# A change to a kernel

A Trainium2 kernel in raw Bass. Each change is traced through the code before it is run; then its result is given, and at the end why.

## The inputs

The reference program's inputs, by name, type and shape:

~~~text
x: float32 [8, 256, 256]
cond_1024: float32 [8, 256]
ctx_1024: float32 [8, 256, 256]
L0_xcond_q_mu: float32 [1, 1, 256]
L0_xcond_q_logsig: float32 [1, 1, 256]
L0_xcond_lnkv_g: float32 [256]
L0_xcond_lnkv_b: float32 [256]
L0_xcond_lnq_g: float32 [256]
L0_xcond_lnq_b: float32 [256]
L0_xcond_lnm_g: float32 [256]
L0_xcond_lnm_b: float32 [256]
L0_xcond_lnp_g: float32 [256]
L0_xcond_lnp_b: float32 [256]
L0_xcond_wk: float32 [256, 256]
L0_xcond_bk: float32 [256]
L0_xcond_wv: float32 [256, 256]
L0_xcond_bv: float32 [256]
L0_xcond_wq: float32 [256, 256]
L0_xcond_bq: float32 [256]
L0_xcond_wu: float32 [256, 256]
L0_xcond_bu: float32 [256]
L0_xcond_w1: float32 [256, 256]
L0_xcond_b1: float32 [256]
L0_xcond_w2: float32 [256, 256]
L0_xcond_b2: float32 [256]
L0_ffn_W_fc: float32 [1024, 256]
L0_ffn_ln_w: float32 [1024]
L0_ffn_ln_b: float32 [1024]
L0_ffn_W_proj: float32 [256, 1024]
~~~

## The kernel

This version passes the check below. Parts that the changes do not touch are left out, as marked.

~~~python
from contextlib import ExitStack
import concourse.bass as bass
from concourse import mybir
F32 = mybir.dt.float32
F16 = mybir.dt.float16
ALU = mybir.AluOpType
ACT = mybir.ActivationFunctionType
AX = mybir.AxisListType
B, N, K, D, H = 8, 256, 256, 256, 1024
ROUNDS = 3
P = 128
C2 = D // P
J2 = N // P
HT = H // P
HALF = 512
LOGIT_SCALE = float(D) ** 0.5
EPS_ATTN = 1e-8
LN_EPS = 1e-5
EPS_TERNARY = 1e-6
STEPS = 2 * B
LEAD = 7
WARM_UP = 11
SUM_STEP = 5
CHUNK = 2 * H * D // P // (ROUNDS - 1) // B
RING = 2
LOW, APPLY = (3, 2), (5, 3)
Q_STATS, Q_APPLY = 3, 2
STAT_SLOTS = 4 * 2 + 3 * B
COL = {name: C2 * i for i, name in enumerate(
    ["lnkv_g", "lnkv_b", "lnq_g", "lnm_g", "lnm_b", "bk", "bv", "b1"])}
COL_LNB = C2 * len(COL)
NCOL = COL_LNB + HT
ROW = {name: D * i for i, name in enumerate(["bu", "q_mu", "q_logsig", "lnp_g", "lnp_b", "b2"])}
ROWS_EARLY = 3 * D
ROW_LNW = D * len(ROW)
ROW_COND = ROW_LNW + H
NROW = ROW_COND + B * D
def build(nc, x, ctx_in, w_nat, w_tr, w_fc_t, w_proj_t, cols, rows, out):
    with ExitStack() as stack:
        def sb(name, shape, dt=F32):
            return stack.enter_context(nc.sbuf_tensor(name, [P] + shape, dt))
        def sem(name):
            return stack.enter_context(nc.semaphore(name))
        ps_t = [stack.enter_context(nc.psum_tensor(f"ps_t{i}", [P, HALF], F32)) for i in range(2)]
        ps_mid = [stack.enter_context(nc.psum_tensor(f"ps_mid{i}", [P, HALF], F32)) for i in range(2)]
        ps_low = [stack.enter_context(nc.psum_tensor(f"ps_low{i}", [P, 2, HALF], F32)) for i in range(2)]
        X = sb("X", [B, J2, D])
        S = sb("S", [B, J2, D])
        Y = sb("Y", [B, J2, D])
        XH = sb("XH", [B, J2, D])
        KT = sb("KT", [B, C2, N])
        V = sb("V", [B, J2, D + 2])
        XT = sb("XT", [2, C2, K])
        PR = sb("PR", [4, J2, K])
        GT = sb("GT", [4, C2, K])
        wn = sb("wn", [5, C2, D])
        wt = sb("wt", [3, C2, D])
        Wkq = sb("Wkq", [C2, D])
        Wvu = sb("Wvu", [C2, D])
        wf = sb("wf", [2 * H * D // P])
        w3 = sb("w3", [2 * H * D // P], F16)
        below = sb("below", [2, CHUNK])
        colv = sb("colv", [NCOL])
        rowv = sb("rowv", [NROW])
        vbias = sb("vbias", [J2, D])
        lnb_out = sb("lnb_out", [J2, D])
        ident = sb("ident", [P])
        ones = sb("ones", [P])
        bcol = sb("bcol", [C2, P])
        lnbh = sb("lnbh", [HT], F16)
        lnbl = sb("lnbl", [HT], F16)
        lnb_row = sb("lnb_row", [D])
        ckv = sb("ckv", [4, 1])
        kgain = sb("kgain", [C2])
        kbias = sb("kbias", [C2])
        b1fold = sb("b1fold", [C2])
        absum = sb("absum", [2])
        thr = sb("thr", [2, 2])
        nmax = sb("nmax", [B, J2])
        rsum = sb("rsum", [B, J2])
        rinv = sb("rinv", [B, J2])
        cinv = sb("cinv", [B, J2, 1])
        mhalf = sb("mhalf", [J2])
        cond_row = rowv[:, ROW_COND:].rearrange("p (b d) -> p b d", b=B)
        def row(name):
            return rowv[:, ROW[name]:ROW[name] + D]
        def col(name, c):
            return colv[:, COL[name] + c:COL[name] + c + 1]
        WK, WV, WU, W1, W2 = range(5)
        TK, TQ, TV = range(3)
        W1g = wt[:, TK]
        WfT = w3[:, 0:C2 * H].rearrange("p (c h) -> p c h", c=C2)
        WpT = w3[:, C2 * H:].rearrange("p (t d) -> p t d", t=HT)
        Gf = KT[:, :, :, :].rearrange("p b c n -> p (b c n)")[:, 0:2 * H].rearrange("p (r h) -> p r h", r=2)
        GC = KT[:, :, :, :].rearrange("p b c n -> p (b c n)")[:, 2 * H:4 * H].rearrange("p (r h) -> p r h", r=2)
        XR = PR[:, 0:2]
        vf = V[:, :, :, :].rearrange("p b j d -> p (b j d)")
        def halves(at, n):
            return vf[:, at:at + n // 2].bitcast(F16)
# ... lines 100 to 104 left out
        XTl = halves(C2 * N, 2 * C2 * N).rearrange("p (u c k) -> p u c k", u=2, c=C2)
        GTh = halves(2 * C2 * N, 2 * HT * P).rearrange("p (r t k) -> p r t k", r=2, t=HT)
        GTl = halves(2 * C2 * N + HT * P, 2 * HT * P).rearrange("p (r t k) -> p r t k", r=2, t=HT)
        ctx_in_sem = [sem(f"ctx_in{u}") for u in range(2)]
        x_in_sem = [sem(f"x_in{u}") for u in range(2)]
        cols_in = sem("cols_in")
        bu_in = sem("bu_in")
        rows_in = sem("rows_in")
        wkq_in = sem("wkq_in")
        wk_in = sem("wk_in")
        wvu_in = sem("wvu_in")
        mlp_in = sem("mlp_in")
        ffn_in = sem("ffn_in")
        stored = sem("stored")
        consts = sem("consts")
        stats_set = sem("stats_set")
        c_ready = sem("c_ready")
        w_prod = sem("w_prod")
        w_fold = sem("w_fold")
        cv_spread = sem("cv_spread")
        sig_ready = sem("sig_ready")
        xc_ready = sem("xc_ready")
        xq_ready = sem("xq_ready")
        xm_ready = sem("xm_ready")
        xf_ready = sem("xf_ready")
        x_scaled = sem("x_scaled")
        x_unit = sem("x_unit")
        y_half = sem("y_half")
        p_gained = sem("p_gained")
# ... lines 134 to 187 left out
        lnc, lnx = Norm("lnc", 2, xc_ready, 1), Norm("lnx", 2, x_unit, 1)
# ... lines 189 to 193 left out
        def flat(t, b):
            return t[:, b].rearrange("p j d -> p (j d)")
        def early(n):
            return isinstance(n, int) and n < 2
        def pairs(eng, step, start=0, lo=1, hi=B // 2 - 1):
            for b in range(start, 2 * lo):
                step(b, b % 2, b, None)
            with eng.Fori(lo, hi) as i:
                for u in range(2):
                    step(2 * i + u, u, None, None)
            for b in range(2 * hi, B):
                step(b, b % 2, None, b)
        def in_rounds(step):
            for s in range(LEAD):
                step(0, s, False)
            for t in range(ROUNDS - 1):
                for s in range(LEAD, STEPS + LEAD):
                    step(t, s, False)
            for s in range(LEAD, STEPS + LEAD):
                step(ROUNDS - 1, s, True)
        def item(t, s, lag, last):
            i = s - lag
            if i < 0 or (last and i >= STEPS):
                return None
            return t + (i // STEPS), (i // B) % 2, i % B
        def ring(t, half, b):
            return t * STEPS + (B + half * B + b)
        T_FFN = B + ROUNDS * STEPS
        FFN_STEP = STEPS
        def bn_rows(dve, ln, at, tiles):
            dve.sem_inc(dve_held, 1)
            for j in range(J2):
                dve.bn_stats(ln.st[:, at, j, 0:6], tiles[:, j]).then_inc(ln.stats_done, 1)
        def bn_sum(dve, ln, n, at):
            if ln.slots == 2 and not early(n):
                dve.wait_ge(ln.coef, n + (ln.base - 1))
            dve.wait_ge(ln.stats_done, J2 * n + J2)
            dve.sem_inc(dve_held, 1)
            for j in range(J2):
                dve.bn_aggr(ln.mv[:, at, j], ln.st[:, at, j]).then_inc(ln.moments, 1)
        def ln_coef(pool, ln, n, at, shift=True):
            if ln.slots == 2 and not early(n):
                pool.wait_ge(ln.used, n * ln.per_item + (ln.base - ln.per_item))
            pool.wait_ge(ln.moments, J2 * n + J2)
            if not shift:
                pool.tensor_tensor(ln.ab[:, at, 0], ln.mv[:, at, :, 1], mhalf[:], ALU.pow).then_inc(ln.coef, 1)
                return
            pool.tensor_tensor(ln.ab[:, at, 0], ln.mv[:, at, :, 1], mhalf[:], ALU.pow).then_inc(ln.chain, 1)
            pool.tensor_scalar(ln.nm[:, at], ln.mv[:, at, :, 0], -1.0, 0.0, ALU.mult, ALU.add).then_inc(ln.chain, 1)
            pool.wait_ge(ln.chain, n * 2 + 2)
            pool.tensor_tensor(ln.ab[:, at, 1], ln.nm[:, at], ln.ab[:, at, 0], ALU.mult).then_inc(ln.coef, 1)
        def ln_apply(act, ln, n, at, src, dst, ready):
            act.wait_ge(ln.coef, n + (1 + ln.base))
            for j in range(J2):
                last = act.activation(dst[:, j], src[:, j], ACT.Identity,
                                      bias=ln.ab[:, at, 1, j:j + 1], scale=ln.ab[:, at, 0, j:j + 1])
            last.then_inc(ready, 1)
        def centre_gain(dve, ln, n, at, src, dst, gain, done):
            dve.wait_ge(ln.moments, J2 * n + J2)
            for j in range(J2):
                dve.scalar_tensor_tensor(out=dst[:, j], in0=src[:, j], scalar=ln.mv[:, at, j, 0:1], in1=gain,
                                         op0=ALU.subtract, op1=ALU.mult).then_inc(done, 1)
        def blocks_t(pe, dst, src):
            for c in range(C2):
                for j in range(J2):
                    last = pe.transpose(dst[:, c * K + j * P:c * K + (j + 1) * P],
                                        src[:, j, c * P:(c + 1) * P], ident[:])
            last.then_inc(t_ready, 1)
        def product(pe, dst, lhs_t, rhs, n=D):
            for m in range(2):
                for c in range(2):
                    last = pe.matmul(dst(m), lhs_t[:, c, m * P:(m + 1) * P], rhs[:, c, 0:n],
                                     start=(c == 0), stop=(c == 1))
            return last
        def staged(t, s, lags, last):
            found = [item(t, s, lag, last) for lag in lags]
            return [it for half, it in enumerate(found) if it and it[1] == half]
        def side(ps):
            return lambda m: ps[:, m * D:(m + 1) * D]
        def copy_xt(act, s, u):
            act.wait_ge(t_ready, s + 1)
            act.wait_ge(mid_ready, s + 1)
            act.activation(XT[:, u].rearrange("p c k -> p (c k)"), ps_t[u][:], ACT.Copy).then_inc(t_copied, 1)
        FOLD_CK, FOLD_CV, FOLD_K, FOLD_V, FOLD_ALL = 3, 8, 10, 12, 15
        TERN_ALL = (ROUNDS - 1) * B
        block = stack.enter_context(nc.Block())
        @block.sync
        def _(sp):
            def load(dst, src, s, b):
                if b >= 2:
                    sp.wait_ge(s[b % 2], 16 * (b // 2))
                sp.dma_start(flat(dst, b), src[b]).then_inc(s[b % 2], 16)
            load(S, c_v, ctx_in_sem, 0)
            load(S, c_v, ctx_in_sem, 1)
            sp.wait_ge(wk_in, 16)
            for b in range(B):
                load(X, x_v, x_in_sem, b)
                if b + 2 < B:
                    load(S, c_v, ctx_in_sem, b + 2)
            sp.dma_start(wn[:, W1:W2 + 1].rearrange("p w c d -> p w (c d)"),
                         w_nat[3:5].rearrange("w p n -> p w n")).then_inc(mlp_in, 16)
            sp.dma_start(rowv[:, ROWS_EARLY:], rows[ROWS_EARLY:].rearrange("(a n) -> a n", a=1)
                         .broadcast_to([P, NROW - ROWS_EARLY])).then_inc(rows_in, 16)
            sp.dma_start(wf[:, 0:C2 * H], w_fc_t).then_inc(ffn_in, 16)
            sp.dma_start(wf[:, C2 * H:], w_proj_t).then_inc(ffn_in, 16)
            with sp.Fori(0, B) as b:
                sp.wait_ge(o_done, 2 * b + 2)
                sp.dma_start(o_v[b], flat(X, b)).then_inc(stored, 16)
            sp.wait_ge(stored, 16 * B)
        @block.gpsimd
        def _(pool):
            pool.memset(ident[:], 0.0).then_inc(consts, 1)
            pool.memset(ones[:], 1.0).then_inc(consts, 1)
            pool.memset(mhalf[:], -0.5).then_inc(consts, 1)
            pool.memset(V[:, :, :, D:D + 1], 1.0).then_inc(consts, 1)
            pool.wait_ge(consts, 1)
            pool.affine_select(out=ident[:], in_=ident[:], compare_op=ALU.not_equal, fill=1.0, base=0,
                               pattern=[[-1, P]], channel_multiplier=1).then_inc(consts, 1)
            pool.wait_ge(consts, 5)
            pool.sem_inc(lni.coef, RING)
            def prologue(b, u, first, last):
                if last is None:
                    ln_coef(pool, lnc, b + 2, u)
                if first is None:
                    ln_coef(pool, lni, b - 2, u)
                if last is None or last < B - 1:
                    ln_coef(pool, lnx, b + 1, 1 - u, shift=False)
                pool.wait_ge(x_unit, b + 1)
                pool.sem_inc(pool_held, 1)
                pool.tensor_tensor(Y[:, b, 1], XH[:, b, 1], row("q_mu"), ALU.add).then_inc(y_ready, J2)
            ln_coef(pool, lnc, 0, 0)
            ln_coef(pool, lnc, 1, 1)
            ln_coef(pool, lnx, 0, 0, shift=False)
            pairs(pool, prologue)
            def rstd_g(r, rt):
# ... lines 329 to 332 left out
                pool.tensor_scalar(grstd[:, rt, 0:1], qsum[:, rt, 0:1], qsum[:, rt, 1:2], H * LN_EPS,
                                   ALU.add, ALU.add).then_inc(g_chain, 1)
                pool.wait_ge(g_chain, 2 * r + 1)
                pool.tensor_tensor(grstd[:, rt, 1:2], grstd[:, rt, 0:1], mhalf[:, 0:1], ALU.pow).then_inc(g_chain, 1)
# ... lines 337 to 340 left out
            def ffn(b, u, rt, last=None):
                if rt == 0:
                    rstd_g(2 * b - 1, 1)
                else:
                    if last is None:
                        ln_coef(pool, lnf, b + 2, u, shift=False)
                    rstd_g(2 * b, 0)
                    pool.wait_ge(xf_ready, 2 * b + 2)
                    pool.sem_inc(pool_held, 1)
                    pool.tensor_tensor(flat(X, b), flat(X, b), lnb_out[:].rearrange("p j d -> p (j d)"),
                                       ALU.add).then_inc(x1_shifted, 1)
            def into_ffn(s):
                if s == FFN_STEP + 1:
                    pool.wait_ge(lnb_copied, 3)
                    ffn(0, 0, 1)
            def norm_coefs(t, s, last):
                for r, half, b in staged(t, s, LOW, last):
                    ln_coef(pool, lnp if half else lnm, r * B + b, b, shift=not half)
            def rounds(t, s, last):
                if s == 2 and t == 0 and not last:
                    pool.wait_ge(rows_in, 16)
                    for b in range(B):
                        pool.tensor_tensor(cond_row[:, b], cond_row[:, b], row("b2"), ALU.add).then_inc(c_ready, 1)
                    pool.wait_ge(c_ready, B)
                if t == 0 and not last and s < 2:
# ... lines 366 to 390 left out
                if it := item(t, s, 5, last):
                    r, half, b = it
                    if half == 0:
                        pool.wait_ge(xm_ready, r * B + (b + 1))
                        for j in range(J2):
                            pool.tensor_tensor(S[:, b, j], S[:, b, j], cond_row[:, b], ALU.add)\
                                .then_inc(s_shifted, 1)
                if last:
                    into_ffn(s)
            in_rounds(rounds)
            def both(b, u, first, last):
                ffn(b, u, 0, last)
                ffn(b, u, 1, last)
            pairs(pool, both, start=1)
            rstd_g(2 * B - 1, 1)
        @block.scalar
        def _(act):
            def load(dst, src, s):
                act.dma_start(dst, src).then_inc(s, 16)
            load(wt[:, TK:TQ + 1].rearrange("p w c d -> p w (c d)"), w_tr[0:2].rearrange("w p n -> p w n"), wkq_in)
            load(colv[:], cols, cols_in)
            load(wn[:, WK].rearrange("p c d -> p (c d)"), w_nat[0], wk_in)
            load(wn[:, WV:WU + 1].rearrange("p w c d -> p w (c d)"), w_nat[1:3].rearrange("w p n -> p w n"), wvu_in)
            load(wt[:, TV].rearrange("p c d -> p (c d)"), w_tr[2], wvu_in)
            load(rowv[:, 0:ROWS_EARLY], rows[0:ROWS_EARLY].rearrange("(a n) -> a n", a=1)
                 .broadcast_to([P, ROWS_EARLY]), bu_in)
            act.sem_inc(t_copied, RING)
            act.sem_inc(mid_read, 2 * RING)
            act.sem_inc(xq_ready, RING)
            ln_apply(act, lnc, 0, 0, S[:, 0], XR[:, 0], xc_ready)
            act.wait_ge(bu_in, 16)
            act.activation(row("q_logsig"), row("q_logsig"), ACT.Exp).then_inc(sig_ready, 1)
            copy_xt(act, 0, 0)
            ln_apply(act, lnc, 1, 1, S[:, 1], XR[:, 1], xc_ready)
            def prologue(b, u, first, last):
                if last is None or last < B - 1:
                    copy_xt(act, b + 1, 1 - u)
                if last is None:
                    ln_apply(act, lnc, b + 2, u, S[:, b + 2], XR[:, u], xc_ready)
                act.wait_ge(lnx.coef, b + 1)
                act.wait_ge(x_scaled, J2 * b + J2)
                act.activation(XH[:, b, 1], XH[:, b, 1], ACT.Copy, scale=lnx.ab[:, u, 0, 1:2]).then_inc(x_unit, 1)
                if first is None:
                    ln_apply(act, lni, b - 2, u, Y[:, b - 2], XH[:, b - 2], xq_ready)
                act.wait_ge(w_fold, FOLD_K)
                act.wait_ge(mid_ready, b + (1 + RING))
                for c in range(C2):
                    act.activation(KT[:, b, c], ps_mid[u][:, c * N:(c + 1) * N], ACT.Identity,
                                   bias=kbias[:, c:c + 1], scale=kgain[:, c:c + 1]).then_inc(mid_read, 1)
            pairs(act, prologue)
            def copy_high(b, u):
                act.wait_ge(t_ready, b + (T_FFN + 1))
                if not early(b):
                    act.wait_ge(f1_ready, 4 * b - 4)
                act.activation(XTh[:, u].rearrange("p c k -> p (c k)"), ps_t[0][:], ACT.Copy).then_inc(xth_ready, 1)
            def gelu_half(r, rt, h):
                act.wait_ge(f1_ready, 2 * r + (h + 1))
                if not early(r):
                    act.wait_ge(gc_done, 2 * r - 2)
                act.activation(Gf[:, rt, h * HALF:(h + 1) * HALF], ps_mid[h][:], ACT.Gelu,
                               accum_out=gsum[:, rt, h:h + 1]).then_inc(gelu_done, 1)
            def square_half(r, rt, h):
                act.wait_ge(gneg_ready, r + 1)
                if not early(r):
                    act.wait_ge(grstd_ready, r - 1)
                act.activation(flat(XH, 2 * rt + h), Gf[:, rt, h * HALF:(h + 1) * HALF], ACT.Square, bias=gneg[:, rt:rt + 1],
                               accum_out=qsum[:, rt, h:h + 1]).then_inc(sq_done, 1)
            def high_half(r, rt, h):
                act.wait_ge(tg_ready, 2 * r + (h + 1))
                if not early(r):
                    act.wait_ge(o_ready, r - 1)
                act.activation(GTh[:, rt, 4 * h:4 * h + 4].rearrange("p t k -> p (t k)"), ps_low[rt][:, h],
                               ACT.Copy).then_inc(gth_ready, 1)
            def ffn(b, u, rt, last=None):
                r = 2 * b + rt
                gelu_half(r, rt, 0)
                gelu_half(r, rt, 1)
                if not (isinstance(r, int) and r == 0):
                    high_half(r - 1, 1 - rt, 0)
                    high_half(r - 1, 1 - rt, 1)
                square_half(r, rt, 0)
                square_half(r, rt, 1)
                if rt == 0 and (last is None or last < B - 1):
                    copy_high(b + 1, 1 - u)
            def into_ffn(s):
                if s == STEPS - 1:
                    copy_high(0, 0)
                if s in (FFN_STEP, FFN_STEP + 1):
                    ffn(0, 0, s - FFN_STEP)
            def apply_norms(t, s, last):
                for r, half, b in staged(t, s, APPLY, last):
                    if half == 0:
                        ln_apply(act, lnm, r * B + b, b, S[:, b], XH[:, b], xm_ready)
                    else:
                        act.wait_ge(lnp.coef, r * B + (b + 1))
                        act.wait_ge(p_gained, r * (J2 * B) + (J2 * b + J2))
                        for j in range(J2):
                            act.activation(XH[:, b, j], XH[:, b, j], ACT.Copy, scale=lnp.ab[:, b, 0, j:j + 1])\
                                .then_inc(p_scaled, 1)
# ... lines 490 to 529 left out
            def both(b, u, first, last):
                ffn(b, u, 0, last)
                ffn(b, u, 1, last)
# ... lines 533 to 536 left out
        def _(dve):
# ... lines 538 to 541 left out
            def rows_c(b, u):
                dve.wait_ge(ctx_in_sem[u], 8 * b + (16 - 8 * u))
                bn_rows(dve, lnc, u, S[:, b])
            def rows_x(b, u):
                dve.wait_ge(x_in_sem[u], 8 * b + (16 - 8 * u))
                bn_rows(dve, lnx, u, X[:, b])
            def rows_y(b, u):
                dve.wait_ge(y_half, b + 1)
                dve.wait_ge(y_ready, J2 * b + J2)
                bn_rows(dve, lni, u, Y[:, b])
            for b in range(2):
                rows_c(b, b)
                bn_sum(dve, lnc, b, b)
            dve.wait_ge(cols_in, 16)
            dve.wait_ge(w_prod, 1)
            for c in range(C2):
                dve.tensor_scalar(Wkq[:, c], ps_mid[0][:, c * D:(c + 1) * D], col("lnkv_g", c), None,
                                  ALU.mult).then_inc(w_fold, 1)
            dve.wait_ge(w_prod, 2)
            dve.tensor_tensor(ckv[:, 0:2, 0], ps_low[0][:, 0, 0:2], colv[:, COL["bk"]:COL["bk"] + 2],
                              ALU.add).then_inc(w_fold, 1)
            for c in range(C2):
                dve.tensor_scalar(kgain[:, c:c + 1], col("lnq_g", c), LOGIT_SCALE, None, ALU.mult).then_inc(w_fold, 1)
            dve.wait_ge(w_prod, 3)
            for c in range(C2):
                dve.tensor_scalar(Wvu[:, c], ps_mid[1][:, c * D:(c + 1) * D], col("lnkv_g", c), None,
                                  ALU.mult).then_inc(w_fold, 1)
            dve.wait_ge(w_prod, 4)
            dve.tensor_tensor(ckv[:, 2:4, 0], ps_low[0][:, 1, 0:2], colv[:, COL["bv"]:COL["bv"] + 2],
                              ALU.add).then_inc(w_fold, 1)
            dve.wait_ge(w_fold, FOLD_CV)
            dve.wait_ge(consts, 5)
            for c in range(C2):
                dve.tensor_scalar(bcol[:, c], ones[:], ckv[:, 2 + c], None, ALU.mult).then_inc(cv_spread, 1)
            dve.wait_ge(w_prod, 5)
            for c in range(C2):
                dve.tensor_scalar(kbias[:, c:c + 1], ps_low[1][:, 0, c:c + 1], col("lnq_g", c), LOGIT_SCALE,
                                  ALU.mult, ALU.mult).then_inc(w_fold, 1)
            rows_x(0, 0)
            bn_sum(dve, lnx, 0, 0)
            dve.wait_ge(bu_in, 16)
            dve.wait_ge(w_prod, 6)
            for j in range(J2):
                dve.tensor_tensor(vbias[:, j], ps_low[1][:, 1, 0:D], row("bu"), ALU.add).then_inc(w_fold, 1)
            dve.wait_ge(sig_ready, 1)
            def prologue(b, u, first, last):
                if last is None:
                    rows_c(b + 2, u)
                if first is None:
                    rows_y(b - 2, u)
                if last is None:
                    bn_sum(dve, lnc, b + 2, u)
                if last is None or last < B - 1:
                    rows_x(b + 1, 1 - u)
                if first is None:
                    bn_sum(dve, lni, b - 2, u)
                centre_gain(dve, lnx, b, u, X[:, b], XH[:, b], row("q_logsig"), x_scaled)
                if last is None or last < B - 1:
                    bn_sum(dve, lnx, b + 1, 1 - u)
                dve.wait_ge(low_ready, b + 1)
                if isinstance(b, int) and b == 0:
                    dve.wait_ge(w_fold, FOLD_V)
                dve.tensor_tensor(V[:, b, :, 0:D], ps_low[u][:, 0].rearrange("p (j d) -> p j d", j=J2), vbias[:],
                                  ALU.add).then_inc(low_read, 2)
                dve.wait_ge(lnx.coef, b + 1)
                dve.wait_ge(x_scaled, J2 * b + J2)
                dve.scalar_tensor_tensor(out=Y[:, b, 0], in0=XH[:, b, 0], scalar=lnx.ab[:, u, 0, 0:1],
                                         in1=row("q_mu"), op0=ALU.mult, op1=ALU.add).then_inc(y_half, 1)
            pairs(dve, prologue)
            def w1_fold():
                dve.wait_ge(mlp_in, 16)
                for c in range(C2):
                    dve.tensor_scalar(W1g[:, c], wn[:, W1, c], col("lnm_g", c), None, ALU.mult).then_inc(w_fold, 1)
                dve.wait_ge(w_prod, 7)
                dve.tensor_tensor(b1fold[:], ps_low[0][:, 1, 0:2], colv[:, COL["b1"]:COL["b1"] + 2],
                                  ALU.add).then_inc(w_fold, 1)
                dve.tensor_copy(lnbh[:], colv[:, COL_LNB:COL_LNB + HT]).then_inc(lnb_parts, 1)
                dve.wait_ge(lnb_parts, 1)
                dve.tensor_tensor(lnbl[:], colv[:, COL_LNB:COL_LNB + HT], lnbh[:], ALU.subtract).then_inc(lnb_parts, 1)
            def stats_f(b, u):
                dve.wait_ge(x1_ready, J2 * b + J2)
                bn_rows(dve, lnf, u, X[:, b])
                bn_sum(dve, lnf, b, u)
            def apply_f(b, u):
                dve.wait_ge(lnf.coef, b + 1)
                if not early(b):
                    dve.wait_ge(t_ready, b + (T_FFN - 1))
                for j in range(J2):
                    dve.tensor_scalar(XR[:, u, j], X[:, b, j], lnf.mv[:, u, j, 0:1], lnf.ab[:, u, 0, j:j + 1],
                                      ALU.subtract, ALU.mult).then_inc(xf_ready, 1)
            def low_parts(b, u):
                dve.wait_ge(xth_ready, b + 1)
                if not early(b):
                    dve.wait_ge(f1_ready, 4 * b - 4)
                dve.tensor_tensor(XTl[:, u].rearrange("p c k -> p (c k)"), ps_t[0][:],
                                  XTh[:, u].rearrange("p c k -> p (c k)"), ALU.subtract).then_inc(xtl_ready, 1)
            def centre(r, rt):
# ... lines 639 to 641 left out
                dve.tensor_scalar(gneg[:, rt:rt + 1], gsum[:, rt, 0:1], gsum[:, rt, 1:2], -1.0 / H,
                                  ALU.add, ALU.mult).then_inc(gneg_ready, 1)
                if not early(r):
                    dve.wait_ge(tg_ready, 2 * r - 2)
                dve.wait_ge(gneg_ready, r + 1)
                for h in range(2):
                    dve.scalar_tensor_tensor(out=GC[:, rt, h * HALF:(h + 1) * HALF],
                                             in0=Gf[:, rt, h * HALF:(h + 1) * HALF], scalar=gneg[:, rt:rt + 1],
                                             in1=rowv[:, ROW_LNW + h * HALF:ROW_LNW + (h + 1) * HALF],
                                             op0=ALU.add, op1=ALU.mult).then_inc(gc_done, 1)
            def low_half(r, rt, h):
                dve.wait_ge(gth_ready, 2 * r + (h + 1))
                if not early(r):
                    dve.wait_ge(o_ready, r - 1)
                dve.tensor_tensor(GTl[:, rt, 4 * h:4 * h + 4].rearrange("p t k -> p (t k)"), ps_low[rt][:, h],
                                  GTh[:, rt, 4 * h:4 * h + 4].rearrange("p t k -> p (t k)"), ALU.subtract)\
                   .then_inc(gtl_ready, 1)
            def result(b, r, rt, ps=ps_t[1]):
                dve.wait_ge(o_ready, r + 1)
                dve.wait_ge(grstd_ready, r + 1)
                dve.wait_ge(x1_shifted, b + 1)
                dve.scalar_tensor_tensor(out=X[:, b, rt], in0=ps[:, 0:D], scalar=grstd[:, rt, 2:3],
                                         in1=X[:, b, rt], op0=ALU.mult, op1=ALU.add).then_inc(o_done, 1)
            def ffn(b, u, rt, last=None):
                r = 2 * b + rt
# ... lines 667 to 679 left out
            def into_ffn(s):
                for b in range(2 * (s - LEAD), min(2 * (s - LEAD) + 2, B)):
                    for j in range(J2):
                        dve.tensor_tensor(X[:, b, j], X[:, b, j], row("lnp_b"), ALU.add).then_inc(x_shifted, 1)
                if s == STEPS - 4:
                    dve.wait_ge(lnb_prod, 1)
                    dve.tensor_copy(lnb_row[0:1, :], ps_low[0][0:1, 1, 0:D]).then_inc(lnb_copied, 1)
                if s == STEPS - 2:
                    dve.wait_ge(lnb_prod, 2)
                    for j in range(J2):
                        dve.tensor_copy(lnb_out[:, j], ps_low[0][:, 1, D:2 * D]).then_inc(lnb_copied, 1)
                if s in (STEPS - 4, STEPS - 2):
                    k = (s - STEPS + 4) // 2
# ... lines 693 to 700 left out
            def rounds(t, s, last):
# ... lines 702 to 704 left out
                def sum_q():
                    if at_q:
                        bn_sum(dve, lnq, (at_q[0] - 1) * B + at_q[2], at_q[2])
# ... lines 708 to 717 left out
                if it := item(t, s, 2, last):
                    r, half, b = it
                    if half == 0:
                        dve.wait_ge(rinv_ready, r * B + (b + 1))
                        for j in range(J2):
                            dve.tensor_scalar(PR[:, b % 4, j], PR[:, b % 4, j], rinv[:, b, j:j + 1], EPS_ATTN,
                                              ALU.mult, ALU.add).then_inc(attn_ready, 1)
                if at_q:
                    r, half, b = at_q
# ... lines 727 to 740 left out
                for at, (r, half, b) in enumerate(tail):
# ... lines 742 to 745 left out
                    if half == 0:
# ... lines 747 to 751 left out
                        for j in range(J2):
                            dve.scalar_tensor_tensor(out=S[:, b, j], in0=ps[:, j, 0:D], scalar=cinv[:, b, j],
                                                     in1=Y[:, b, j], op0=ALU.mult, op1=ALU.add).then_inc(low_read, 1)
                        ln = lnm
                    else:
                        dve.wait_ge(s_shifted, r * (J2 * B) + (J2 * b + J2))
                        dve.tensor_tensor(flat(S, b), ps[:, 0], flat(S, b), ALU.add).then_inc(low_read, 2)
                        if fold:
                            ternary_below(part, cut)
# ... lines 761 to 768 left out
                if head and s == SUM_STEP:
                    dve.tensor_scalar(thr[:, 0], ps_low[0][:, 1, D + 2:D + 4], 1.0 / (H * D), EPS_TERNARY,
                                      ALU.mult, ALU.add).then_inc(thr_ready, 1)
                    dve.wait_ge(thr_ready, 1)
                    dve.tensor_scalar(thr[:, 1], thr[:, 0], -0.5, None, ALU.mult).then_inc(thr_ready, 1)
                    dve.wait_ge(thr_ready, 2)
                    dve.tensor_scalar(thr[:, 0], thr[:, 1], -1.0, None, ALU.mult).then_inc(thr_ready, 1)
                    dve.wait_ge(thr_ready, 3)
                if head and s == 1:
# ... lines 778 to 780 left out
            def ternary_below(n, cut):
                dve.tensor_scalar(below[:, n % 2], wf[:, cut], thr[:, 1, n // B:n // B + 1], None, ALU.is_lt)\
                   .then_inc(below_ready, 1)
            def ternary_above(n, cut):
                dve.wait_ge(below_ready, n + 1)
                dve.scalar_tensor_tensor(out=w3[:, cut], in0=wf[:, cut], scalar=thr[:, 0, n // B:n // B + 1],
                                         in1=below[:, n % 2], op0=ALU.is_gt, op1=ALU.subtract).then_inc(tern_ready, 1)
            in_rounds(rounds)
            def both(b, u, first, last):
                ffn(b, u, 0, last)
                ffn(b, u, 1, last)
            pairs(dve, both, start=1)
            for h in range(2):
                low_half(2 * B - 1, 1, h)
            result(B - 1, 2 * B - 2, 0)
            result(B - 1, 2 * B - 1, 1, ps_t[0])
        @block.tensor
        def _(pe):
            pe.sem_inc(mid_ready, RING)
            def column(dst, w, v):
                for m in range(C2):
                    for c in range(C2):
                        last = pe.matmul(dst[:, m:m + 1], w[:, c, m * P:(m + 1) * P], v(c),
                                         start=(c == 0), stop=(c == C2 - 1))
                return last
            def context_t(b, u):
                pe.wait_ge(xc_ready, b + 1)
                pe.wait_ge(t_copied, b + 1)
                blocks_t(pe, ps_t[u], XR[:, u])
            pe.wait_ge(consts, 2)
            for _ in range(WARM_UP):
                pe.matmul(ps_t[1][:, 0:P], ones[:], ones[:], start=True, stop=True)
            pe.wait_ge(wkq_in, 16)
            product(pe, side(ps_mid[0]), wt[:, TK], wt[:, TQ]).then_inc(w_prod, 1)
            pe.wait_ge(cols_in, 16)
            pe.wait_ge(wk_in, 16)
            column(ps_low[0][:, 0], wn[:, WK], lambda c: col("lnkv_b", c)).then_inc(w_prod, 1)
            pe.wait_ge(wvu_in, 32)
            product(pe, side(ps_mid[1]), wt[:, TV], wn[:, WU]).then_inc(w_prod, 1)
            column(ps_low[0][:, 1], wn[:, WV], lambda c: col("lnkv_b", c)).then_inc(w_prod, 1)
            pe.wait_ge(consts, 5)
            context_t(0, 0)
            pe.wait_ge(w_fold, FOLD_CK)
            column(ps_low[1][:, 0], wt[:, TQ], lambda c: ckv[:, c]).then_inc(w_prod, 1)
            pe.wait_ge(cv_spread, 2)
            for c in range(C2):
                last = pe.matmul(ps_low[1][:, 1, 0:D], bcol[:, c], wn[:, WU, c], start=(c == 0), stop=(c == C2 - 1))
            last.then_inc(w_prod, 1)
            def keys_values(b, u):
                pe.wait_ge(t_copied, b + (1 + RING))
                if isinstance(b, int) and b == 0:
                    pe.wait_ge(w_fold, FOLD_V)
                pe.wait_ge(low_read, 2 * b + 2)
                product(pe, side(ps_low[u][:, 0]), XT[:, u], Wvu).then_inc(low_ready, 1)
                pe.wait_ge(mid_read, 2 * b + 2)
                product(pe, side(ps_mid[u]), Wkq, XT[:, u]).then_inc(mid_ready, 1)
            def prologue(b, u, first, last):
                if last is None or last < B - 1:
                    context_t(b + 1, 1 - u)
                keys_values(b, u)
            pairs(pe, prologue)
            pe.wait_ge(mlp_in, 16)
            pe.wait_ge(low_read, 2 * (B - 1) + 2 * RING)
            column(ps_low[0][:, 1], wn[:, W1], lambda c: col("lnm_b", c)).then_inc(w_prod, 1)
            def rows_t(b, u):
                pe.wait_ge(xf_ready, 2 * b + 2)
                if isinstance(b, int) and b == 0:
                    pe.wait_ge(t_copied, T_FFN + RING)
                else:
                    pe.wait_ge(xtl_ready, b)
                blocks_t(pe, ps_t[0], XR[:, u])
            def fc(b, u, r, rt):
                if rt == 0:
                    pe.wait_ge(xtl_ready, b + 1)
                for h in range(2):
                    if isinstance(r, int) and r == 0:
                        pe.wait_ge(mid_read, 2 * T_FFN + 2 * RING)
                    else:
                        pe.wait_ge(gelu_done, 2 * r + (h - 1))
                    parts = [(c, part) for c in range(C2) for part in (XTh, XTl)]
# ... lines 861 to 877 left out
            def proj(r, rt, ps=ps_t[1]):
                pe.wait_ge(gtl_ready, 2 * r + 2)
                if ps is ps_t[1] and not (isinstance(r, int) and r == 0):
                    pe.wait_ge(o_done, r)
                for k in range(HT):
                    for part in (GTh, GTl):
                        last = pe.matmul(ps[:, 0:D], part[:, rt, k], WpT[:, k],
                                         start=(k == 0 and part is GTh), stop=(k == HT - 1 and part is GTl))
                last.then_inc(o_ready, 1)
            def ffn(b, u, rt, last=None):
                r = 2 * b + rt
                first = isinstance(b, int) and b == 0
                fc(b, u, r, rt)
                if rt == 1 or not first:
                    hidden_t(r - 1, 1 - rt)
                if rt == 0 and (last is None or last < B - 1):
                    rows_t(b + 1, 1 - u)
                if not first:
                    proj(r - 2, rt)
# ... lines 897 to 913 left out
            def rounds(t, s, last):
# ... lines 915 to 922 left out
                if it := item(t, s, 1, last):
# ... lines 924 to 927 left out
                    if half == 0:
                        product(pe, side(ps_mid[b % 2]), KT[:, b], XT[:, b % 2]).then_inc(mid_ready, 1)
                    else:
                        product(pe, side(ps_mid[b % 2]), W1g, XT[:, b % 2]).then_inc(mid_ready, 1)
                for r, half, b in staged(t, s, LOW, last):
                    n = ring(r, half, b)
                    ps = ps_low[b % 2]
                    if half == 0:
                        pe.wait_ge(attn_ready, r * (J2 * B) + (J2 * b + J2))
                        pe.wait_ge(low_read, 2 * n + 2)
                        if t == 0 and s == 3 and not last:
                            pe.wait_ge(w_fold, FOLD_ALL)
                        if t == 0 and s == SUM_STEP and not last:
                            pe.wait_ge(mag_ready, 2)
                            pe.matmul(ps[:, 1, D + 2:D + 4], ones[:], absum[:], start=True, stop=True)
                        product(pe, lambda m: ps[:, m, 0:D + 1], PR[:, b % 4], V[:, b], D + 1).then_inc(low_ready, 1)
                    else:
                        pe.wait_ge(mid_read, 2 * n + (2 + 2 * RING))
                        pe.wait_ge(low_read, 2 * n + 2)
                        product(pe, side(ps[:, 0]), GT[:, b % 4], wn[:, W2]).then_inc(low_ready, 1)
                if last:
                    into_ffn(s)
            in_rounds(rounds)
            def both(b, u, first, last):
                ffn(b, u, 0, last)
                ffn(b, u, 1, last)
# ... lines 954 to 957 left out
def kernel(**inputs):
    import numpy as np
    import concourse.bacc as bacc
    from concourse.bass_utils import run_bass_kernel_spmd
    g = {k: np.asarray(v) for k, v in inputs.items()}
    xc = {k[len("L0_xcond_"):]: v for k, v in g.items() if k.startswith("L0_xcond_")}
    def tiles(w):
        r, c = w.shape
        return w.reshape(r // P, P, c).transpose(1, 0, 2).reshape(P, -1)
    def columns(v):
        return v.reshape(-1, P).T
    arrays = {
        "x": g["x"],
        "ctx": g["ctx_1024"],
        "w_nat": np.stack([tiles(xc[n]) for n in ("wk", "wv", "wu", "w1", "w2")]),
        "w_tr": np.stack([tiles(xc[n].T) for n in ("wk", "wq", "wv")]),
        "w_fc_t": tiles(g["L0_ffn_W_fc"].T),
        "w_proj_t": tiles(g["L0_ffn_W_proj"].T),
        "cols": np.concatenate([columns(xc[n]) for n in COL] + [columns(g["L0_ffn_ln_b"])], axis=1),
        "rows": np.concatenate([xc[n].reshape(-1) for n in ROW] + [g["L0_ffn_ln_w"], g["cond_1024"].reshape(-1)]),
    }
    arrays = {k: np.ascontiguousarray(v) for k, v in arrays.items()}
    nc = bacc.Bacc("TRN2", target_bir_lowering=False, num_devices=1)
    aps = [nc.dram_tensor(k, v.shape, mybir.dt.from_np(v.dtype), kind="ExternalInput").ap() for k, v in arrays.items()]
    out = nc.dram_tensor("out", g["x"].shape, F32, kind="ExternalOutput").ap()
# ... lines 983 to 986 left out
~~~

## The check

Each version is built for the chip and then run in the instruction-level simulator with its race detector on. The run must end, and the outputs must be finite and agree with the reference within bounds. A version can fail by a data race, a semaphore race, a deadlock, NaN or inf, wrong values, a read of memory that it has not written, or a refusal by the build. The simulator fills memory that was never written with NaN and refuses most reads of bytes that still belong to an earlier tile. The race detector takes semaphore waits and drains, with what follows from them, as order. Queue order serves between TensorE's matmuls and transposes, except in the row-tile case below; on another engine it does not order a compute instruction's write after an earlier compute instruction's read, whatever the distance. It also counts as data races, when nothing orders them, two engines on one PSUM bank and 32-partition quadrant, reads included; two matmuls from different row tiles of one tiling mode into one bank and quadrant; and two Pool instructions in which different Q7 cores both read or both write the same 16 partitions, the cores being counted from each operand's start partition. A wait on an engine's compute instruction covers its earlier compute instructions. Most reads of SBUF or PSUM bytes last written under another tensor's name are refused, padding included.

## Change 1, to the kernel above

~~~diff
--- before.py
+++ after.py
@@ -53,7 +53,8 @@
         XT = sb("XT", [2, C2, K])
         PR = sb("PR", [4, J2, K])
         GT = sb("GT", [4, C2, K])
-        wn = sb("wn", [5, C2, D])
+        wn = sb("wn", [3, C2, D])
+        raw = sb("raw", [2, C2, D])
         wt = sb("wt", [3, C2, D])
         Wkq = sb("Wkq", [C2, D])
         Wvu = sb("Wvu", [C2, D])
@@ -66,11 +67,10 @@
         lnb_out = sb("lnb_out", [J2, D])
         ident = sb("ident", [P])
         ones = sb("ones", [P])
-        bcol = sb("bcol", [C2, P])
+        spread = sb("spread", [2 * C2, P])
         lnbh = sb("lnbh", [HT], F16)
         lnbl = sb("lnbl", [HT], F16)
         lnb_row = sb("lnb_row", [D])
-        ckv = sb("ckv", [4, 1])
         kgain = sb("kgain", [C2])
         kbias = sb("kbias", [C2])
         b1fold = sb("b1fold", [C2])
@@ -86,7 +86,7 @@
             return rowv[:, ROW[name]:ROW[name] + D]
         def col(name, c):
             return colv[:, COL[name] + c:COL[name] + c + 1]
-        WK, WV, WU, W1, W2 = range(5)
+        WU, W1, W2 = range(3)
         TK, TQ, TV = range(3)
         W1g = wt[:, TK]
         WfT = w3[:, 0:C2 * H].rearrange("p (c h) -> p c h", c=C2)
@@ -111,8 +111,9 @@
         bu_in = sem("bu_in")
         rows_in = sem("rows_in")
         wkq_in = sem("wkq_in")
-        wk_in = sem("wk_in")
-        wvu_in = sem("wvu_in")
+        wv_in = sem("wv_in")
+        wu_in = sem("wu_in")
+        raw_ready = sem("raw_ready")
         mlp_in = sem("mlp_in")
         ffn_in = sem("ffn_in")
         stored = sem("stored")
@@ -121,7 +122,7 @@
         c_ready = sem("c_ready")
         w_prod = sem("w_prod")
         w_fold = sem("w_fold")
-        cv_spread = sem("cv_spread")
+        spread_ready = sem("spread_ready")
         sig_ready = sem("sig_ready")
         xc_ready = sem("xc_ready")
         xq_ready = sem("xq_ready")
@@ -274,7 +275,7 @@
             act.wait_ge(t_ready, s + 1)
             act.wait_ge(mid_ready, s + 1)
             act.activation(XT[:, u].rearrange("p c k -> p (c k)"), ps_t[u][:], ACT.Copy).then_inc(t_copied, 1)
-        FOLD_CK, FOLD_CV, FOLD_K, FOLD_V, FOLD_ALL = 3, 8, 10, 12, 15
+        FOLD_W, FOLD_K, FOLD_V, FOLD_ALL = 6, 8, 10, 13
         TERN_ALL = (ROUNDS - 1) * B
         block = stack.enter_context(nc.Block())
         @block.sync
@@ -285,13 +286,13 @@
                 sp.dma_start(flat(dst, b), src[b]).then_inc(s[b % 2], 16)
             load(S, c_v, ctx_in_sem, 0)
             load(S, c_v, ctx_in_sem, 1)
-            sp.wait_ge(wk_in, 16)
+            sp.wait_ge(wv_in, 16)
             for b in range(B):
                 load(X, x_v, x_in_sem, b)
                 if b + 2 < B:
                     load(S, c_v, ctx_in_sem, b + 2)
             sp.dma_start(wn[:, W1:W2 + 1].rearrange("p w c d -> p w (c d)"),
-                         w_nat[3:5].rearrange("w p n -> p w n")).then_inc(mlp_in, 16)
+                         w_nat[1:3].rearrange("w p n -> p w n")).then_inc(mlp_in, 16)
             sp.dma_start(rowv[:, ROWS_EARLY:], rows[ROWS_EARLY:].rearrange("(a n) -> a n", a=1)
                          .broadcast_to([P, NROW - ROWS_EARLY])).then_inc(rows_in, 16)
             sp.dma_start(wf[:, 0:C2 * H], w_fc_t).then_inc(ffn_in, 16)
@@ -409,14 +410,23 @@
                 act.dma_start(dst, src).then_inc(s, 16)
             load(wt[:, TK:TQ + 1].rearrange("p w c d -> p w (c d)"), w_tr[0:2].rearrange("w p n -> p w n"), wkq_in)
             load(colv[:], cols, cols_in)
-            load(wn[:, WK].rearrange("p c d -> p (c d)"), w_nat[0], wk_in)
-            load(wn[:, WV:WU + 1].rearrange("p w c d -> p w (c d)"), w_nat[1:3].rearrange("w p n -> p w n"), wvu_in)
-            load(wt[:, TV].rearrange("p c d -> p (c d)"), w_tr[2], wvu_in)
+            load(wt[:, TV].rearrange("p c d -> p (c d)"), w_tr[2], wv_in)
+            load(wn[:, WU].rearrange("p c d -> p (c d)"), w_nat[0], wu_in)
             load(rowv[:, 0:ROWS_EARLY], rows[0:ROWS_EARLY].rearrange("(a n) -> a n", a=1)
                  .broadcast_to([P, ROWS_EARLY]), bu_in)
             act.sem_inc(t_copied, RING)
             act.sem_inc(mid_read, 2 * RING)
             act.sem_inc(xq_ready, RING)
+            def copy_raw(i):
+                act.wait_ge(w_prod, i + 1)
+                act.activation(raw[:, i].rearrange("p c d -> p (c d)"), ps_mid[i][:], ACT.Copy).then_inc(raw_ready, 1)
+            act.wait_ge(cols_in, 16)
+            act.wait_ge(consts, 2)
+            for c in range(C2):
+                act.activation(spread[:, c], ones[:], ACT.Copy, scale=col("lnkv_b", c)).then_inc(spread_ready, 1)
+                act.activation(spread[:, C2 + c], ones[:], ACT.Copy, scale=col("bv", c)).then_inc(spread_ready, 1)
+            copy_raw(0)
+            copy_raw(1)
             ln_apply(act, lnc, 0, 0, S[:, 0], XR[:, 0], xc_ready)
             act.wait_ge(bu_in, 16)
             act.activation(row("q_logsig"), row("q_logsig"), ACT.Exp).then_inc(sig_ready, 1)
@@ -557,32 +567,19 @@
             for c in range(C2):
                 dve.tensor_scalar(Wkq[:, c], ps_mid[0][:, c * D:(c + 1) * D], col("lnkv_g", c), None,
                                   ALU.mult).then_inc(w_fold, 1)
-            dve.wait_ge(w_prod, 2)
-            dve.tensor_tensor(ckv[:, 0:2, 0], ps_low[0][:, 0, 0:2], colv[:, COL["bk"]:COL["bk"] + 2],
-                              ALU.add).then_inc(w_fold, 1)
             for c in range(C2):
                 dve.tensor_scalar(kgain[:, c:c + 1], col("lnq_g", c), LOGIT_SCALE, None, ALU.mult).then_inc(w_fold, 1)
-            dve.wait_ge(w_prod, 3)
+            dve.wait_ge(w_prod, 2)
             for c in range(C2):
                 dve.tensor_scalar(Wvu[:, c], ps_mid[1][:, c * D:(c + 1) * D], col("lnkv_g", c), None,
                                   ALU.mult).then_inc(w_fold, 1)
-            dve.wait_ge(w_prod, 4)
-            dve.tensor_tensor(ckv[:, 2:4, 0], ps_low[0][:, 1, 0:2], colv[:, COL["bv"]:COL["bv"] + 2],
-                              ALU.add).then_inc(w_fold, 1)
-            dve.wait_ge(w_fold, FOLD_CV)
-            dve.wait_ge(consts, 5)
-            for c in range(C2):
-                dve.tensor_scalar(bcol[:, c], ones[:], ckv[:, 2 + c], None, ALU.mult).then_inc(cv_spread, 1)
-            dve.wait_ge(w_prod, 5)
+            rows_x(0, 0)
+            bn_sum(dve, lnx, 0, 0)
+            dve.wait_ge(w_prod, 3)
             for c in range(C2):
                 dve.tensor_scalar(kbias[:, c:c + 1], ps_low[1][:, 0, c:c + 1], col("lnq_g", c), LOGIT_SCALE,
                                   ALU.mult, ALU.mult).then_inc(w_fold, 1)
-            rows_x(0, 0)
-            bn_sum(dve, lnx, 0, 0)
             dve.wait_ge(bu_in, 16)
-            dve.wait_ge(w_prod, 6)
-            for j in range(J2):
-                dve.tensor_tensor(vbias[:, j], ps_low[1][:, 1, 0:D], row("bu"), ALU.add).then_inc(w_fold, 1)
             dve.wait_ge(sig_ready, 1)
             def prologue(b, u, first, last):
                 if last is None:
@@ -598,9 +595,12 @@
                 centre_gain(dve, lnx, b, u, X[:, b], XH[:, b], row("q_logsig"), x_scaled)
                 if last is None or last < B - 1:
                     bn_sum(dve, lnx, b + 1, 1 - u)
+                if isinstance(b, int) and b == 0:
+                    dve.wait_ge(w_prod, 4)
+                    for j in range(J2):
+                        dve.tensor_tensor(vbias[:, j], ps_low[1][:, 1, 0:D], row("bu"), ALU.add).then_inc(w_fold, 1)
+                    dve.wait_ge(w_fold, FOLD_V)
                 dve.wait_ge(low_ready, b + 1)
-                if isinstance(b, int) and b == 0:
-                    dve.wait_ge(w_fold, FOLD_V)
                 dve.tensor_tensor(V[:, b, :, 0:D], ps_low[u][:, 0].rearrange("p (j d) -> p j d", j=J2), vbias[:],
                                   ALU.add).then_inc(low_read, 2)
                 dve.wait_ge(lnx.coef, b + 1)
@@ -612,7 +612,7 @@
                 dve.wait_ge(mlp_in, 16)
                 for c in range(C2):
                     dve.tensor_scalar(W1g[:, c], wn[:, W1, c], col("lnm_g", c), None, ALU.mult).then_inc(w_fold, 1)
-                dve.wait_ge(w_prod, 7)
+                dve.wait_ge(w_prod, 5)
                 dve.tensor_tensor(b1fold[:], ps_low[0][:, 1, 0:2], colv[:, COL["b1"]:COL["b1"] + 2],
                                   ALU.add).then_inc(w_fold, 1)
                 dve.tensor_copy(lnbh[:], colv[:, COL_LNB:COL_LNB + HT]).then_inc(lnb_parts, 1)
@@ -797,11 +797,12 @@
         @block.tensor
         def _(pe):
             pe.sem_inc(mid_ready, RING)
-            def column(dst, w, v):
+            def column(dst, *pairs):
                 for m in range(C2):
-                    for c in range(C2):
-                        last = pe.matmul(dst[:, m:m + 1], w[:, c, m * P:(m + 1) * P], v(c),
-                                         start=(c == 0), stop=(c == C2 - 1))
+                    for i, (w, v) in enumerate(pairs):
+                        for c in range(C2):
+                            last = pe.matmul(dst[:, m:m + 1], w[:, c, m * P:(m + 1) * P], v(c),
+                                             start=(i + c == 0), stop=(i == len(pairs) - 1 and c == C2 - 1))
                 return last
             def context_t(b, u):
                 pe.wait_ge(xc_ready, b + 1)
@@ -812,26 +813,30 @@
                 pe.matmul(ps_t[1][:, 0:P], ones[:], ones[:], start=True, stop=True)
             pe.wait_ge(wkq_in, 16)
             product(pe, side(ps_mid[0]), wt[:, TK], wt[:, TQ]).then_inc(w_prod, 1)
-            pe.wait_ge(cols_in, 16)
-            pe.wait_ge(wk_in, 16)
-            column(ps_low[0][:, 0], wn[:, WK], lambda c: col("lnkv_b", c)).then_inc(w_prod, 1)
-            pe.wait_ge(wvu_in, 32)
+            pe.wait_ge(wv_in, 16)
+            pe.wait_ge(wu_in, 16)
             product(pe, side(ps_mid[1]), wt[:, TV], wn[:, WU]).then_inc(w_prod, 1)
-            column(ps_low[0][:, 1], wn[:, WV], lambda c: col("lnkv_b", c)).then_inc(w_prod, 1)
             pe.wait_ge(consts, 5)
             context_t(0, 0)
-            pe.wait_ge(w_fold, FOLD_CK)
-            column(ps_low[1][:, 0], wt[:, TQ], lambda c: ckv[:, c]).then_inc(w_prod, 1)
-            pe.wait_ge(cv_spread, 2)
-            for c in range(C2):
-                last = pe.matmul(ps_low[1][:, 1, 0:D], bcol[:, c], wn[:, WU, c], start=(c == 0), stop=(c == C2 - 1))
-            last.then_inc(w_prod, 1)
+            pe.wait_ge(cols_in, 16)
+            pe.wait_ge(raw_ready, 1)
+            column(ps_low[1][:, 0], (wt[:, TQ], lambda c: col("bk", c)), (raw[:, 0], lambda c: col("lnkv_b", c)))\
+                .then_inc(w_prod, 1)
+            def value_bias():
+                pe.wait_ge(raw_ready, 2)
+                pe.wait_ge(spread_ready, 2 * C2)
+                rhs = [raw[:, 1, c] for c in range(C2)] + [wn[:, WU, c] for c in range(C2)]
+                for i in range(2 * C2):
+                    last = pe.matmul(ps_low[1][:, 1, 0:D], spread[:, i], rhs[i], start=(i == 0), stop=(i == 2 * C2 - 1))
+                last.then_inc(w_prod, 1)
             def keys_values(b, u):
                 pe.wait_ge(t_copied, b + (1 + RING))
-                if isinstance(b, int) and b == 0:
-                    pe.wait_ge(w_fold, FOLD_V)
+                if isinstance(b, int) and b < 2:
+                    pe.wait_ge(w_fold, FOLD_K if b else FOLD_W)
                 pe.wait_ge(low_read, 2 * b + 2)
                 product(pe, side(ps_low[u][:, 0]), XT[:, u], Wvu).then_inc(low_ready, 1)
+                if isinstance(b, int) and b == 0:
+                    value_bias()
                 pe.wait_ge(mid_read, 2 * b + 2)
                 product(pe, side(ps_mid[u]), Wkq, XT[:, u]).then_inc(mid_ready, 1)
             def prologue(b, u, first, last):
@@ -841,7 +846,7 @@
             pairs(pe, prologue)
             pe.wait_ge(mlp_in, 16)
             pe.wait_ge(low_read, 2 * (B - 1) + 2 * RING)
-            column(ps_low[0][:, 1], wn[:, W1], lambda c: col("lnm_b", c)).then_inc(w_prod, 1)
+            column(ps_low[0][:, 1], (wn[:, W1], lambda c: col("lnm_b", c))).then_inc(w_prod, 1)
             def rows_t(b, u):
                 pe.wait_ge(xf_ready, 2 * b + 2)
                 if isinstance(b, int) and b == 0:
@@ -969,7 +974,7 @@
     arrays = {
         "x": g["x"],
         "ctx": g["ctx_1024"],
-        "w_nat": np.stack([tiles(xc[n]) for n in ("wk", "wv", "wu", "w1", "w2")]),
+        "w_nat": np.stack([tiles(xc[n]) for n in ("wu", "w1", "w2")]),
         "w_tr": np.stack([tiles(xc[n].T) for n in ("wk", "wq", "wv")]),
         "w_fc_t": tiles(g["L0_ffn_W_fc"].T),
         "w_proj_t": tiles(g["L0_ffn_W_proj"].T),
~~~

### Trace

1. Hunks in order.
- SBUF: `wn` goes from 5 slices to 3; `raw` [2, C2, D] is new; `bcol` becomes `spread` [4, P]; `ckv` goes.
- Indices: `WU, W1, W2 = range(3)`.
- Semaphores: `wv_in`, `wu_in`, `raw_ready` replace `wk_in`, `wvu_in`; `cv_spread` becomes `spread_ready`.
- Constants: FOLD_W, FOLD_K, FOLD_V, FOLD_ALL = 6, 8, 10, 13.
- SP: waits `wv_in`; loads `w_nat[1:3]` into `wn[:, W1:W2 + 1]`.
- ACT: new loads; four writes of `spread`; `copy_raw(0)` and `copy_raw(1)` read `ps_mid[0]` and `ps_mid[1]` into `raw`.
- DVE: `ckv` and `bcol` blocks go; `w_prod` waits renumbered; `rows_x(0, 0)` moves up; `vbias` moves into `prologue` at b = 0; `w1_fold` waits `w_prod` 5.
- PE: `column` takes pairs; two early `column` calls go; `value_bias` is new; `keys_values` waits change.
- Host: `w_nat` holds wu, w1, w2.

2. Do indices and loads agree? `w_nat[0]` is wu and goes to `wn[:, 0]`. `w_nat[1:3]` is w1, w2 and goes to `wn[:, 1:3]`. Each of `wv_in` and `wu_in` has one DMA, and PE waits 16 on both before the product of `wt[:, TV]` and `wn[:, WU]`. `raw` adds 4 KiB per partition, `wn` gives back 4 KiB, and `spread` adds 1 KiB over `bcol`, so growth is small.

3. Semaphore counts. `w_prod`, all from PE: 1 for the `ps_mid[0]` product, 2 for the `ps_mid[1]` product, 3 for the key-bias `column`, 4 for `value_bias`, 5 for the W1 `column`. The DVE waits 1, 2, 3, 4, 5 match those. `w_fold`, all from DVE: `Wkq` 1–2, `kgain` 3–4, `Wvu` 5–6, `kbias` 7–8, `vbias` 9–10, `W1g` 11–12, `b1fold` 13. This gives FOLD_W = 6, FOLD_K = 8, FOLD_V = 10, FOLD_ALL = 13, as declared.

4. `spread` on ACT. The instruction is `act.activation(spread[:, c], ones[:], ACT.Copy, scale=col("lnkv_b", c))`. The operands are fp32 SBUF, and the scale is a [128, 1] pointer, which the Trainium skill ("ScalarE: Activation LUTs") allows for scale and bias. `cols_in` 16 covers `colv`. `consts` 2 is the second Pool increment, the memset of `ones`. The four writes go to slices 0, 2, 1, 3, which are disjoint. PE reads them after `pe.wait_ge(spread_ready, 2 * C2)`, so every slice is written first.

5. Who touches `ps_mid[0]` after the first product? It is [128, 512] fp32, one whole 2 KiB bank on all four quadrants.
- PE writes it and raises `w_prod` to 1.
- ACT: `act.wait_ge(w_prod, i + 1)` with i = 0, then `act.activation(raw[:, i]..., ps_mid[i][:], ACT.Copy)` reads columns 0–511.
- DVE: `dve.wait_ge(cols_in, 16)`, `dve.wait_ge(w_prod, 1)`, then `dve.tensor_scalar(Wkq[:, c], ps_mid[0][:, c * D:(c + 1) * D], ...)` reads columns 0–255 and 256–511.

Both readers are ordered after the PE write. The question is whether they are ordered with each other.

6. Is the DVE read after the ACT read? The printed DVE waits before it are `ctx_in_sem`, `lnc.stats_done`, `cols_in` and `w_prod` 1; `bn_sum` skips its `coef` wait because b = 0, 1 are `early`. None derives from `raw_ready`, whose only waits are on PE: `pe.wait_ge(raw_ready, 1)` after the second product, and `raw_ready` 2 in `value_bias`. The increment to `w_prod` 1 precedes `copy_raw(0)` itself. Lines 538 to 541 at the head of the DVE block are left out; the diff does not touch them and `raw_ready` is a new name, so they hold no wait on it.

7. Is the ACT read after the DVE read? Before `copy_raw(0)` ACT has waited only `cols_in` 16, `consts` 2 and `w_prod` 1. `consts` comes from Pool memsets that wait on nothing from DVE. `w_prod` 1 follows `consts` 2 and `wkq_in` 16 only. The first `w_fold` wait on ACT is `act.wait_ge(w_fold, FOLD_K)` inside `prologue`, long after. Neither direction has an edge. The Trainium skill ("PSUM — Partial Sum Buffer") states that ScalarE and VectorE on one bank and quadrant collide even when both only read, and the check counts that pair as a data race. In the passing code only DVE read this bank at this point. The new ACT read makes an unordered pair on `ps_mid[0]`.

8. `ps_mid[1]` has the same shape of access. `copy_raw(1)` waits `w_prod` 2. DVE runs `dve.wait_ge(w_prod, 2)` and then reads `ps_mid[1]` for `Wvu`. `w_prod` 2 follows only `wv_in`, `wu_in` and earlier PE work. Again both readers are released by one increment, with nothing between them: a second unordered pair.

9. Overwrites of `ps_mid` in `keys_values`. At b = 0 PE waits `t_copied` 3, `w_fold` 6, and in `value_bias` `raw_ready` 2, before `product(pe, side(ps_mid[0]), Wkq, ...)`. These cover the DVE reads (counts 1–2 and 5–6) and both ACT copies, so b = 0 and b = 1 overwrite after all readers. `mid_read` starts at 4, which meets the waits 2 and 4.

10. `ps_low[1]`, two banks. Bank half 0: the key-bias `column` writes columns 0–1, DVE reads them for `kbias` after `w_prod` 3, and `keys_values(1, 1)` overwrites them after `w_fold` 8. Half 1: `value_bias` writes it, DVE reads it after `w_prod` 4 at b = 0. The removed `pe.wait_ge(w_fold, FOLD_V)` no longer guards half 1, but the prologue products write only `ps_low[u][:, 0]`, and the later `low_read` wait of 18 follows DVE `V` writes issued after `dve.wait_ge(w_fold, FOLD_V)`. Within `column`, m = 0 finishes its four matmuls before m = 1 starts, so `start` clears no open group.

11. Cycle check at the start. ACT's `copy_raw(1)` needs `w_prod` 2, which PE gives without ACT compute. `context_t(0, 0)` needs `xc_ready` 1 from `ln_apply`, which follows both copies. `column` then finds `raw_ready` at 2. DVE's wait for `w_prod` 4 at b = 0 needs `context_t(1, 1)`, `t_copied` 3 and `w_fold` 6; ACT's `copy_xt(act, 0, 0)` and `ln_apply` for item 1 need only `bu_in`, `t_ready` 1 and `lnc.coef`, which Pool gives before its prologue. The removed `dve.wait_ge(consts, 5)` guarded the read of `ones` that left with it. No cycle appears in these lines.

12. Values. `raw[:, 0]` holds wk·wq in the layout [p, c, d] with rows c·128 + p. The key bias becomes wqᵀ-tile·bk plus (wk·wq)ᵀ·lnkv_b, equal to the earlier product with `ckv` = wkᵀ·lnkv_b + bk. The value bias pairs `spread` 0–1 (lnkv_b) with `raw[:, 1]` (wv·wu) and `spread` 2–3 (bv) with wu, matching the earlier (lnkv_b·wv + bv)·wu.

13. Weighing. Counts, values and the printed wait graph hold. The unordered ScalarE and VectorE reads of `ps_mid[0]` (steps 5–7) lack an edge on every schedule and come first; the pair on `ps_mid[1]` (step 8) follows. The version is expected to fail by a PSUM bank conflict, reported as a data race between `copy_raw(0)` and the `Wkq` fold.

Verdict before the run: it fails with a data race (chance of passing: 4 in 100).

### Result

The version failed with a data race.

~~~text
PsumBankConflict: PSUM bank conflict (core 0): Activation READ(ps_mid0) and the earlier DVE READ(ps_mid0) both use PSUM bank 2, partitions 0-31, and nothing orders them: the earlier instruction is DVE instruction #12 and engine Activation is only synchronized with DVE instructions through #0.
Prior Instruction I-2011 : DVE TensorScalarPtr out=[dt.float32@Wkq_set+256:[[512, 128], [1, 256]]] in=[dt.float32@ps_mid0_set+256:[[512, 128], [1, 256]], dt.float32@colv_set+1:[[24, 128], [1, 1]]] op0=AluOpType.mult reverse0=False op1=AluOpType.bypass reverse1=False apply_transpose=False is_tensor_scalar_addr=False is_scalar_tensor_tensor=False is_tensor_tensor_scan=False negate_second_output=False  update:S[w_fold]++1
Current Instruction I-931 : ACT Activation wait:S[w_prod]>=1 out=[dt.float32@raw_set:[[1024, 128], [1, 512]]] in=[dt.float32@ps_mid0_set:[[512, 128], [1, 512]], 0, 1, 0] func=ActivationFunctionType.Copy  update:S[raw_ready]++1
~~~

## Trying a fix

Steps 5 to 7 found it: I-931 is `copy_raw(0)` and I-2011 is the c = 1 `Wkq` fold, both reading `ps_mid0` in bank 2 with no order. Step 8's `ps_mid[1]` pair needs the same. ACT must wait for the folds, at `w_fold` 2 and 6.

~~~diff
--- before.py
+++ after.py
@@ -420,4 +420,5 @@
             def copy_raw(i):
                 act.wait_ge(w_prod, i + 1)
+                act.wait_ge(w_fold, (2, FOLD_W)[i])
                 act.activation(raw[:, i].rearrange("p c d -> p (c d)"), ps_mid[i][:], ACT.Copy).then_inc(raw_ready, 1)
             act.wait_ge(cols_in, 16)
~~~

`w_fold` 2 follows both `Wkq` reads and 6 follows both `Wvu` reads, so each copy starts after VectorE has left its bank. The new risk is a cycle, but the printed VectorE lines up to count 6 wait only for loads, its own statistics and `w_prod` 1 and 2, none of which needs ScalarE compute. PE overwrites stay behind `raw_ready` 2. What remains is a fault hidden by the first, perhaps around the moved `vbias` lines or in unprinted code. Chance of passing: 88 in 100.

The patched version passed the check.

The run confirms that the patched version passes the check; it was not run on a chip. The patch cures the `ps_mid[0]` fault. The `ps_mid[1]` wait was not tested alone, so the run does not show that it is needed. ACT gives up starting a copy before the folds of its bank end, and `ln_apply` for item 0 now follows all four. `act.wait_ge(w_prod, i + 1)` is now implied by the new wait.

## Why change 1 failed

The Trainium skill ("PSUM — Partial Sum Buffer") gives the rule and the check agrees: ScalarE and VectorE on one bank and quadrant collide, reads against reads included. Before the change DVE was the only printed reader of `ps_mid[0]` and `ps_mid[1]` at this point, so no order between readers was needed. A run on the chip would be at risk: per that skill page, overlapping reads raise `PSUM_COLLISION` and mostly return wrong data.

The trace in hindsight. The verdict before the run was right; steps 5 to 7 decided it. Step 12 is false in a detail that does not touch the verdict: it says that `raw[:, 0]` holds wk·wq, but `wt[:, TK]` and `wt[:, TQ]` hold transposed weights, so the product is wk·wqᵀ. The key bias is then wq·bk plus (wk·wqᵀ)ᵀ·lnkv_b, which still equals the earlier result, as the step concludes. Step 8's pair on `ps_mid[1]` was never reported by a run; the patched version orders it by `w_fold` 6, together with the first pair by `w_fold` 2. The patched version keeps the counts of step 3 and the waits of steps 9 and 10. Step 11 says that `copy_xt(act, 0, 0)` and the `ln_apply` for item 1 need only `bu_in`, `t_ready` 1 and `lnc.coef`; `copy_xt` also waits for `mid_ready` 1, which `pe.sem_inc(mid_ready, RING)` meets at the start, so the conclusion stands. The start gains one link with the patch, since both copies now wait for DVE's folds; in the printed lines those need no ACT compute, and the run ended without a deadlock.

To carry over. When a change adds a ScalarE or VectorE access to a PSUM bank and quadrant that the other of the two engines also accesses, reads included, check that a wait or a chain of waits orders the two; a shared wait on the matmul's semaphore orders each after the matmul's write but not with each other.
